# Selective-scan phase: a fourth scan-output buffer, and the upper-channel delta work re-divided between ScalarE and VectorE and spread over finer step slots

A Trainium2 kernel in raw Bass, reviewed for correctness before it was run.

## The reference

~~~python
import numpy as np
import jax
import jax.numpy as jnp
def _softmax(x, axis=-1):
    return jax.nn.softmax(x, axis=axis)
def _gelu(x):
    return jax.nn.gelu(x, approximate=True)
def _silu(x):
    return jax.nn.silu(x)
def _sigmoid(x):
    return jax.nn.sigmoid(x)
def _layernorm(x, axis=-1, eps=1e-5):
    m = jnp.mean(x, axis=axis, keepdims=True)
    v = jnp.var(x, axis=axis, keepdims=True)
    return (x - m) / jnp.sqrt(v + eps)
def _scatter_add(tgt, idx, src, axis=0):
    return tgt.at[idx].add(src)
def _segment_sum(src, seg, n):
    return jax.ops.segment_sum(src, seg, n)
kernel_name = 'mk_conv_attn_hybrid_d2_conv_nhwc96_667c4a'
def setup_inputs(seed: int = 0):
    np.random.seed(seed)
    _w = jnp.asarray
    def _rec_inputs():
        import jax
        import jax.numpy as jnp
        _gk = jax.random.key(seed)
        x = -0.0005963 + 1.001 * jax.random.normal(jax.random.fold_in(_gk, 1), (8, 64, 64, 96), jnp.float32)
        return x
    x = _rec_inputs()
    def _L0_conv_setup():
        import jax, jax.numpy as jnp
        import numpy as np
        B_SZ, H, W, D_MODEL = (8, 64, 64, 96)
        D_INNER, D_STATE, DT_RANK, K = (192, 16, 6, 4)
        def _perms(h_dim, w_dim):
            h = np.arange(h_dim)[:, None]
            w = np.arange(w_dim)[None, :]
            diag = (h * w_dim + (h + w) % w_dim).T.ravel()
            anti = (h * w_dim + (w - h) % w_dim).T.ravel()
            return (jnp.asarray(diag), jnp.asarray(anti), jnp.asarray(np.argsort(diag)), jnp.asarray(np.argsort(anti)))
        def _ss2d(x, in_proj_w, conv_w, conv_b, x_proj_weight, dt_projs_weight, dt_projs_bias, A_logs, Ds, ln_w, ln_b, out_proj_w):
            Bsz, Hh, Ww, _ = x.shape
            L = Hh * Ww
            xz = x @ in_proj_w.T
            xh, z = jnp.split(xz, 2, axis=-1)
            xc = jnp.transpose(xh, (0, 3, 1, 2))
            xc = jax.lax.conv_general_dilated(xc, conv_w, (1, 1), 'SAME', feature_group_count=D_INNER, dimension_numbers=('NCHW', 'OIHW', 'NCHW'))
            xc = jax.nn.silu(xc + conv_b[None, :, None, None])
            diag, anti, inv_d, inv_a = _perms(Hh, Ww)
            xf = xc.reshape(Bsz, D_INNER, L)
            s0 = xf[..., diag]
            s1 = xf[..., anti]
            xs = jnp.stack([s0, s1, s0[..., ::-1], s1[..., ::-1]], axis=1)
            x_dbl = jnp.einsum('bkdl,kcd->bkcl', xs, x_proj_weight)
            dts, Bs, Cs = jnp.split(x_dbl, [DT_RANK, DT_RANK + D_STATE], axis=2)
            dts = jnp.einsum('bkrl,kdr->bkdl', dts, dt_projs_weight)
            delta = jax.nn.softplus(dts + dt_projs_bias[None, :, :, None])
            A = -jnp.exp(A_logs).reshape(K, D_INNER, D_STATE)
            Dk = Ds.reshape(K, D_INNER)
            uL = jnp.moveaxis(xs, -1, 0)
            dL = jnp.moveaxis(delta, -1, 0)
            BL = jnp.moveaxis(Bs, -1, 0)
            CL = jnp.moveaxis(Cs, -1, 0)
            def step(hst, inp):
                u_t, d_t, B_t, C_t = inp
                hst = hst * jnp.exp(d_t[..., None] * A) + (d_t * u_t)[..., None] * B_t[:, :, None, :]
                return (hst, jnp.einsum('bkdn,bkn->bkd', hst, C_t))
            h0 = jnp.zeros((Bsz, K, D_INNER, D_STATE), jnp.float32)
            _, yL = jax.lax.scan(step, h0, (uL, dL, BL, CL))
            ys = jnp.moveaxis(yL, 0, -1) + Dk[None, :, :, None] * xs
            y01 = ys[:, 0:2] + ys[:, 2:4][..., ::-1]
            y = y01[:, 0][..., inv_d] + y01[:, 1][..., inv_a]
            y = jnp.transpose(y, (0, 2, 1))
            mu = y.mean(-1, keepdims=True)
            var = ((y - mu) ** 2).mean(-1, keepdims=True)
            yn = (y - mu) * jax.lax.rsqrt(var + 1e-05) * ln_w + ln_b
            yn = yn.reshape(Bsz, Hh, Ww, D_INNER)
            out = yn * jax.nn.silu(z) @ out_proj_w.T
            return out
        key = jax.random.key(seed)
        ks = jax.random.split(key, 8)
        dt = jnp.exp(jax.random.uniform(ks[5], (K, D_INNER)) * (np.log(0.1) - np.log(0.001)) + np.log(0.001))
        dt = jnp.clip(dt, 0.0001, None)
        inv_dt = dt + jnp.log(-jnp.expm1(-dt))
        return {'x': jax.random.normal(ks[0], (B_SZ, H, W, D_MODEL), jnp.float32), 'in_proj_w': jax.random.normal(ks[1], (2 * D_INNER, D_MODEL), jnp.float32) * D_MODEL ** (-0.5), 'conv_w': jax.random.normal(ks[2], (D_INNER, 1, 3, 3), jnp.float32) * 0.2, 'conv_b': jnp.zeros((D_INNER,), jnp.float32), 'x_proj_weight': jax.random.normal(ks[3], (K, DT_RANK + 2 * D_STATE, D_INNER), jnp.float32) * D_INNER ** (-0.5), 'dt_projs_weight': jax.random.uniform(ks[4], (K, D_INNER, DT_RANK), jnp.float32, -DT_RANK ** (-0.5), DT_RANK ** (-0.5)), 'dt_projs_bias': inv_dt, 'A_logs': jnp.log(jnp.tile(jnp.arange(1, D_STATE + 1, dtype=jnp.float32), (K * D_INNER, 1))), 'Ds': jnp.ones((K * D_INNER,), jnp.float32), 'ln_w': jnp.ones((D_INNER,), jnp.float32), 'ln_b': jnp.zeros((D_INNER,), jnp.float32), 'out_proj_w': jax.random.normal(ks[6], (D_MODEL, D_INNER), jnp.float32) * D_INNER ** (-0.5)}
    _L0_conv_all = _L0_conv_setup()
    _L0_conv_in = {k: v for k, v in _L0_conv_all.items() if k in ('in_proj_w', 'conv_w', 'conv_b', 'x_proj_weight', 'dt_projs_weight', 'dt_projs_bias', 'A_logs', 'Ds', 'ln_w', 'ln_b', 'out_proj_w', )}
    del _L0_conv_all
    def _L1_attn_setup():
        import jax, jax.numpy as jnp
        import numpy as np
        N_HEADS = 6
        key = jax.random.key(seed)
        ks = jax.random.split(key, 5)
        B, N, E = (4, 2048, 96)
        scale = 0.02
        return {'x': jax.random.normal(ks[0], (B, N, E), dtype=jnp.float32), 'Wqkv': jax.random.normal(ks[1], (E, 3 * E), dtype=jnp.float32) * scale, 'bqkv': jax.random.normal(ks[2], (3 * E,), dtype=jnp.float32) * scale, 'Wff': jax.random.normal(ks[3], (E, E), dtype=jnp.float32) * scale, 'bff': jax.random.normal(ks[4], (E,), dtype=jnp.float32) * scale}
    _L1_attn_all = _L1_attn_setup()
    _L1_attn_in = {k: v for k, v in _L1_attn_all.items() if k in ('Wqkv', 'bqkv', 'Wff', 'bff', )}
    del _L1_attn_all
    def _L1_ffn_setup():
        import jax, jax.numpy as jnp
        import numpy as np
        def _float_quantize(x, exp_bits, man_bits):
            bias = 2 ** (exp_bits - 1) - 1
            _, e = jnp.frexp(x)
            e = e - 1
            e = jnp.maximum(e, 1 - bias)
            scale = jnp.exp2((e - man_bits).astype(x.dtype))
            q = jnp.round(x / scale) * scale
            max_val = jnp.asarray((2.0 - 2.0 ** (-man_bits)) * 2.0 ** bias, x.dtype)
            q = jnp.where(jnp.abs(q) > max_val, jnp.sign(q) * jnp.inf, q)
            return jnp.where(x == 0, jnp.zeros_like(x), q)
        EXP_MUL, MAN_MUL = (5, 2)
        EXP_ACC, MAN_ACC = (5, 10)
        q_mul = lambda x: _float_quantize(x, EXP_MUL, MAN_MUL)
        q_acc = lambda x: _float_quantize(x, EXP_ACC, MAN_ACC)
        def _qlinear(x, W, b):
            y = q_acc(jnp.einsum('bsk,nk->bsn', q_mul(x), q_mul(W)))
            return q_acc(y + q_mul(b))
        key = jax.random.key(seed)
        ks = jax.random.split(key, 5)
        n_embd, hidden = (96, 4 * 96)
        B, S = (16, 4096)
        s_in = 1.0 / np.sqrt(n_embd)
        s_h = 1.0 / np.sqrt(hidden)
        return {'x': jax.random.normal(ks[0], (B, S, n_embd), jnp.float32), 'W1': jax.random.normal(ks[1], (hidden, n_embd), jnp.float32) * s_in, 'b1': jax.random.normal(ks[2], (hidden,), jnp.float32) * s_in, 'W2': jax.random.normal(ks[3], (n_embd, hidden), jnp.float32) * s_h, 'b2': jax.random.normal(ks[4], (n_embd,), jnp.float32) * s_h}
    _L1_ffn_all = _L1_ffn_setup()
    _L1_ffn_in = {k: v for k, v in _L1_ffn_all.items() if k in ('W1', 'b1', 'W2', 'b2', )}
    del _L1_ffn_all
    return {
        "x": x,
        "L0_conv_in_proj_w": _L0_conv_in["in_proj_w"],
        "L0_conv_conv_w": _L0_conv_in["conv_w"],
        "L0_conv_conv_b": _L0_conv_in["conv_b"],
        "L0_conv_x_proj_weight": _L0_conv_in["x_proj_weight"],
        "L0_conv_dt_projs_weight": _L0_conv_in["dt_projs_weight"],
        "L0_conv_dt_projs_bias": _L0_conv_in["dt_projs_bias"],
        "L0_conv_A_logs": _L0_conv_in["A_logs"],
        "L0_conv_Ds": _L0_conv_in["Ds"],
        "L0_conv_ln_w": _L0_conv_in["ln_w"],
        "L0_conv_ln_b": _L0_conv_in["ln_b"],
        "L0_conv_out_proj_w": _L0_conv_in["out_proj_w"],
        "L1_attn_Wqkv": _L1_attn_in["Wqkv"],
        "L1_attn_bqkv": _L1_attn_in["bqkv"],
        "L1_attn_Wff": _L1_attn_in["Wff"],
        "L1_attn_bff": _L1_attn_in["bff"],
        "L1_ffn_W1": _L1_ffn_in["W1"],
        "L1_ffn_b1": _L1_ffn_in["b1"],
        "L1_ffn_W2": _L1_ffn_in["W2"],
        "L1_ffn_b2": _L1_ffn_in["b2"],
    }
def reference(x, L0_conv_in_proj_w, L0_conv_conv_w, L0_conv_conv_b, L0_conv_x_proj_weight, L0_conv_dt_projs_weight, L0_conv_dt_projs_bias, L0_conv_A_logs, L0_conv_Ds, L0_conv_ln_w, L0_conv_ln_b, L0_conv_out_proj_w, L1_attn_Wqkv, L1_attn_bqkv, L1_attn_Wff, L1_attn_bff, L1_ffn_W1, L1_ffn_b1, L1_ffn_W2, L1_ffn_b2):
    import jax
    import jax.numpy as jnp
    def _L0_conv_ref(x, in_proj_w, conv_w, conv_b, x_proj_weight, dt_projs_weight, dt_projs_bias, A_logs, Ds, ln_w, ln_b, out_proj_w):
        import jax, jax.numpy as jnp
        import numpy as np
        B_SZ, H, W, D_MODEL = (8, 64, 64, 96)
        D_INNER, D_STATE, DT_RANK, K = (192, 16, 6, 4)
        def _perms(h_dim, w_dim):
            h = np.arange(h_dim)[:, None]
            w = np.arange(w_dim)[None, :]
            diag = (h * w_dim + (h + w) % w_dim).T.ravel()
            anti = (h * w_dim + (w - h) % w_dim).T.ravel()
            return (jnp.asarray(diag), jnp.asarray(anti), jnp.asarray(np.argsort(diag)), jnp.asarray(np.argsort(anti)))
        def _ss2d(x, in_proj_w, conv_w, conv_b, x_proj_weight, dt_projs_weight, dt_projs_bias, A_logs, Ds, ln_w, ln_b, out_proj_w):
            Bsz, Hh, Ww, _ = x.shape
            L = Hh * Ww
            xz = x @ in_proj_w.T
            xh, z = jnp.split(xz, 2, axis=-1)
            xc = jnp.transpose(xh, (0, 3, 1, 2))
            xc = jax.lax.conv_general_dilated(xc, conv_w, (1, 1), 'SAME', feature_group_count=D_INNER, dimension_numbers=('NCHW', 'OIHW', 'NCHW'))
            xc = jax.nn.silu(xc + conv_b[None, :, None, None])
            diag, anti, inv_d, inv_a = _perms(Hh, Ww)
            xf = xc.reshape(Bsz, D_INNER, L)
            s0 = xf[..., diag]
            s1 = xf[..., anti]
            xs = jnp.stack([s0, s1, s0[..., ::-1], s1[..., ::-1]], axis=1)
            x_dbl = jnp.einsum('bkdl,kcd->bkcl', xs, x_proj_weight)
            dts, Bs, Cs = jnp.split(x_dbl, [DT_RANK, DT_RANK + D_STATE], axis=2)
            dts = jnp.einsum('bkrl,kdr->bkdl', dts, dt_projs_weight)
            delta = jax.nn.softplus(dts + dt_projs_bias[None, :, :, None])
            A = -jnp.exp(A_logs).reshape(K, D_INNER, D_STATE)
            Dk = Ds.reshape(K, D_INNER)
            uL = jnp.moveaxis(xs, -1, 0)
            dL = jnp.moveaxis(delta, -1, 0)
            BL = jnp.moveaxis(Bs, -1, 0)
            CL = jnp.moveaxis(Cs, -1, 0)
            def step(hst, inp):
                u_t, d_t, B_t, C_t = inp
                hst = hst * jnp.exp(d_t[..., None] * A) + (d_t * u_t)[..., None] * B_t[:, :, None, :]
                return (hst, jnp.einsum('bkdn,bkn->bkd', hst, C_t))
            h0 = jnp.zeros((Bsz, K, D_INNER, D_STATE), jnp.float32)
            _, yL = jax.lax.scan(step, h0, (uL, dL, BL, CL))
            ys = jnp.moveaxis(yL, 0, -1) + Dk[None, :, :, None] * xs
            y01 = ys[:, 0:2] + ys[:, 2:4][..., ::-1]
            y = y01[:, 0][..., inv_d] + y01[:, 1][..., inv_a]
            y = jnp.transpose(y, (0, 2, 1))
            mu = y.mean(-1, keepdims=True)
            var = ((y - mu) ** 2).mean(-1, keepdims=True)
            yn = (y - mu) * jax.lax.rsqrt(var + 1e-05) * ln_w + ln_b
            yn = yn.reshape(Bsz, Hh, Ww, D_INNER)
            out = yn * jax.nn.silu(z) @ out_proj_w.T
            return out
        return _ss2d(x, in_proj_w, conv_w, conv_b, x_proj_weight, dt_projs_weight, dt_projs_bias, A_logs, Ds, ln_w, ln_b, out_proj_w)
    def _L1_attn_ref(x, Wqkv, bqkv, Wff, bff):
        import jax, jax.numpy as jnp
        import numpy as np
        N_HEADS = 6
        B, N, E = x.shape
        H = N_HEADS
        D = E // H
        qkv = x @ Wqkv + bqkv
        q, k, v = jnp.split(qkv, 3, axis=-1)
        q = q.reshape(B, N, H, D).transpose(0, 2, 1, 3)
        k = k.reshape(B, N, H, D).transpose(0, 2, 1, 3)
        v = v.reshape(B, N, H, D).transpose(0, 2, 1, 3)
        attn = jnp.einsum('bhnd,bhmd->bhnm', q, k) * D ** (-0.5)
        y = jnp.einsum('bhnm,bhmd->bhnd', attn, v)
        y = y.transpose(0, 2, 1, 3).reshape(B, N, E)
        return y @ Wff + bff
    def _L1_ffn_ref(x, W1, b1, W2, b2):
        import jax, jax.numpy as jnp
        import numpy as np
        def _float_quantize(x, exp_bits, man_bits):
            bias = 2 ** (exp_bits - 1) - 1
            _, e = jnp.frexp(x)
            e = e - 1
            e = jnp.maximum(e, 1 - bias)
            scale = jnp.exp2((e - man_bits).astype(x.dtype))
            q = jnp.round(x / scale) * scale
            max_val = jnp.asarray((2.0 - 2.0 ** (-man_bits)) * 2.0 ** bias, x.dtype)
            q = jnp.where(jnp.abs(q) > max_val, jnp.sign(q) * jnp.inf, q)
            return jnp.where(x == 0, jnp.zeros_like(x), q)
        EXP_MUL, MAN_MUL = (5, 2)
        EXP_ACC, MAN_ACC = (5, 10)
        q_mul = lambda x: _float_quantize(x, EXP_MUL, MAN_MUL)
        q_acc = lambda x: _float_quantize(x, EXP_ACC, MAN_ACC)
        def _qlinear(x, W, b):
            y = q_acc(jnp.einsum('bsk,nk->bsn', q_mul(x), q_mul(W)))
            return q_acc(y + q_mul(b))
        h = jax.nn.relu(_qlinear(x, W1, b1))
        y = _qlinear(h, W2, b2)
        return y
    def _gn(v, G=32, eps=1e-5):
        B_, H_, W_, C_ = v.shape
        g = v.reshape(B_, H_, W_, G, C_ // G)
        m = jnp.mean(g, axis=(1, 2, 4), keepdims=True)
        s = jnp.var(g, axis=(1, 2, 4), keepdims=True)
        return ((g - m) / jnp.sqrt(s + eps)).reshape(v.shape)
    def _ln_c(v, eps=1e-6):
        m = jnp.mean(v, axis=-1, keepdims=True)
        s = jnp.var(v, axis=-1, keepdims=True)
        return (v - m) / jnp.sqrt(s + eps)
    def _ln_t(v, eps=1e-5):
        m = jnp.mean(v, axis=-1, keepdims=True)
        s = jnp.var(v, axis=-1, keepdims=True)
        return (v - m) / jnp.sqrt(s + eps)
    def _to_tokens(v):
        B_, H_, W_, C_ = v.shape
        return v.reshape(B_, H_ * W_, C_)
    def _from_tokens(t, like):
        return t.reshape(like.shape)
    x = x + _L0_conv_ref(_gn(x), L0_conv_in_proj_w, L0_conv_conv_w, L0_conv_conv_b, L0_conv_x_proj_weight, L0_conv_dt_projs_weight, L0_conv_dt_projs_bias, L0_conv_A_logs, L0_conv_Ds, L0_conv_ln_w, L0_conv_ln_b, L0_conv_out_proj_w)
    t = _to_tokens(x)
    t = t + _L1_attn_ref(_ln_t(t), L1_attn_Wqkv, L1_attn_bqkv, L1_attn_Wff, L1_attn_bff)
    t = t + _L1_ffn_ref(_ln_t(t), L1_ffn_W1, L1_ffn_b1, L1_ffn_W2, L1_ffn_b2)
    x = _from_tokens(t, x)
    return x
_drawn_inputs = setup_inputs
def setup_inputs(seed=0):
    import zlib
    import numpy as np
    out = dict(_drawn_inputs(seed))
    spreads = {'L0_conv_conv_b': (0.0, 0.1),
     'L0_conv_Ds': (1.0, 0.2),
     'L0_conv_ln_w': (1.0, 0.2),
     'L0_conv_ln_b': (0.0, 0.1)}
    factors = {'L0_conv_x_proj_weight': 2.746,
     'L0_conv_dt_projs_weight': 5.149,
     'L0_conv_dt_projs_bias': 3.288,
     'L0_conv_A_logs': 3.676}
    for name, (base, spread) in spreads.items():
        noise = np.random.default_rng([zlib.crc32(name.encode()), seed]).standard_normal(out[name].shape)
        drawn = base * np.exp(spread * noise) if base else spread * noise
        out[name] = jnp.asarray(drawn.astype(out[name].dtype))
    for name, factor in factors.items():
        out[name] = (out[name] * factor).astype(out[name].dtype)
    return out
~~~

## The kernel before

This version passed the check below.

Parts that the change does not touch are left out, as marked.

~~~python
from contextlib import ExitStack
import concourse.bass as bass
import numpy as np
from concourse import mybir
F32 = mybir.dt.float32
F16 = mybir.dt.float16
BF16 = mybir.dt.bfloat16
F8 = mybir.dt.float8e5
ALU = mybir.AluOpType
ACT = mybir.ActivationFunctionType
AX_X = mybir.AxisListType.X
P = 128
B, H, W, D = 8, 64, 64, 96
L = H * W
DI, NS, RANK, K = 192, 16, 6, 4
DLO, DHI = 128, DI - 128
T = 512
NCH = L // T
GD = P // NS
NBLK = DI // 32
NSTEP = DI // GD // 2
NGRP = 2 * NSTEP
K_ORDER = (0, 2, 1, 3)
ROWS = T // W
TT = L // P
QT = T // P
WP = W + 2
FF = 4 * D
FM = FF // P
HEADS = 6
EPS_GN, EPS_LN = 1e-5, 1e-5
XCLAMP = 30.0
NPH = 5
N_LOADS = 27
N_PREP = 5 + 27
ENGINES = 5
def build(nc, io, out, nb=B):
    ctx = ExitStack()
    with ctx:
        def sb(name, shape, dt=F32):
            return ctx.enter_context(nc.sbuf_tensor(name, shape, dt))
        def sem(name):
            return ctx.enter_context(nc.semaphore(name))
# ... lines 44 to 82 left out
        ARENA = 25600
        arena = sb("arena", [P, ARENA])
        ps = ctx.enter_context(nc.psum_tensor("ps", [P, 8, T], F32))
# ... lines 86 to 131 left out
        XT_AT = ARENA - WP * WP
# ... lines 133 to 139 left out
        w_1 = cvw(FF, D)
        w_2 = cvw(FM * D).rearrange("p (m d) -> p m d", d=D)
        w_b1 = cvw(FM)
        w_b2 = cvw(D)
        w_sp = cvw(4 * P, 3 * 32)
        w_o = cvw(2 * D).rearrange("p (z d) -> p z d", d=D)
        lnw, lnb = cvw(2), cvw(2)
        DUPW = ROWS * 2 * W + 72
        cv = Carve()
        cv(TT * D)
        dup_b = [[cv(DUPW) for _ in range(2)] for _ in range(2)]
        cv = Carve()
        delta_lo, du_lo = cv(T), cv(T)
        mixed = cv(T)
        bc_raw = cv(T)
        rest, rest_du = cv(T), cv(T)
        parts = [cv(3 * T // 2).bitcast(BF16).rearrange("p (c t) -> p c t", t=T) for _ in range(3)]
        packed = [[cv(NBLK * T // 2, 3 * 32).bitcast(BF16).rearrange("p (j t) -> p j t", t=T) for _ in range(2)] for _ in range(2)]
        b_rep = [cv(T) for _ in range(2)]
        c_rep = [cv(T) for _ in range(2)]
        t_e, t_q, t_l = cv(T), cv(T), cv(T)
        RDA, RH, RW = 2, 3, 4
        decay = [cv(2 * T).rearrange("p (a t) -> p a t", t=T) for _ in range(RDA)]
        hst = [cv(2 * T).rearrange("p (a t) -> p a t", t=T) for _ in range(RH)]
        wgt = [cv(2 * T).rearrange("p (a t) -> p a t", t=T) for _ in range(RW)]
        state = cv(NGRP)
        cv = Carve()
        cv(TT * D)
        x1 = cv(TT * D).rearrange("p (t d) -> p t d", d=D)
        dup_d, dup_a, dup_h = ([cv(DUPW) for _ in range(2)] for _ in range(3))
        y_sh = [cv(T, DHI) for _ in range(2)]
        yv = [[cv(T), cv(T, DHI)] for _ in range(2)]
        sqv = [[cv(T), cv(T, DHI)] for _ in range(2)]
        zv = [[cv(T), cv(T, DHI)] for _ in range(2)]
        xn = [cv(T, D) for _ in range(2)]
        scaled = cv(TT * D).rearrange("p (t d) -> p t d", d=D)
        var_t, sd_t, rs_t = cv(TT), cv(TT), cv(TT)
        cv = Carve()
        xa = cv(TT * (D + 1)).rearrange("p (t d) -> p t d", d=D + 1)
        assert cv.at <= TT * D + TT
        cv.at = TT * D
        cv(TT * D)
        cv(64)
# ... lines 183 to 202 left out
        def doubled(ap):
            return ap[:, 0:ROWS * 2 * W].rearrange("p (r w) -> p r w", w=2 * W)
        def seq_rows(ap, r0):
            return ap.rearrange("p (w h) -> p h w", h=H)[:, bass.ds(r0, ROWS), :]
        STEPS = [st for h in range(0, 4, 2) for st in ((h, 0), (h, 1), (h + 1, 0), (h + 1, 1), (h, 2), (h + 1, 2))]
        SUMS = {4: (0, 1), 7: (2, 3), 8: (4,), 9: (5,), 11: (6, 7), 13: (8, 9), 14: (10,), 15: (11,)}
        LO_SUMMED = 10
        def group(s, a):
            i, j = STEPS[s]
            return (2 * j + a) * 4 + i
        def first_part(v):
            return v.bitcast(BF16).rearrange("p (t h) -> p t h", h=2)[:, :, 1]
        class Chunk:
            def __init__(self, b, kk, c, first=False):
                self.b, self.kk, self.c, self.first = b, kk, c, first
                self.k = K_ORDER[kk]
# ... lines 219 to 228 left out
        def chunks(eng, b, body, pre):
            def at(kk, c, par, first=False):
                ch = Chunk(b, kk, c, first)
                ch.par = par
# ... lines 233 to 241 left out
        def _(sp):
# ... lines 243 to 253 left out
            for dst, name in loads:
                sp.dma_start(dst if isinstance(dst, bass.AP) else dst[:, :], io[name]).then_inc(w_loaded, 16)
            for par in range(2):
                sp.sem_inc(stored[par], 16)
# ... lines 258 to 263 left out
            with sp.Fori(0, nb) as b:
# ... lines 265 to 279 left out
                def pre(ch):
# ... lines 281 to 285 left out
                    for v in range(3):
                        if v == 2:
                            replicate(ch)
                        wait_apart(sp, last_du_done if v == 1 else split_last, ch.n(1, 1) if v == 1 else ch.n(2, v // 2 + 1))
                        wait_apart(sp, split_first, ch.n(6, 2 * v + 2))
                        for to, blk, row in moves[v]:
                            sp.dma_start(to[:, blk, :], parts[v][row:row + 32, :, :]).then_inc(packed_in[v], 16)
                chunks(sp, b, lambda ch, nx, kind: pre(nx) if nx else None, pre)
                rendezvous(sp, b, 2)
# ... lines 295 to 306 left out
        def _(pool):
# ... lines 308 to 313 left out
            for t in range(9):
                pool.tensor_tensor(wconv[:, t, 0:DLO], w_in[:, 0:DLO], w_cw[:, t, 0:DLO], ALU.mult).then_inc(w_prep, 1)
                for z in range(2):
                    pool.tensor_tensor(wconv[:, t, DLO + z * DHI:DLO + (z + 1) * DHI], w_in[:, DLO:DI], w_cw[:, t, DLO:DI],
                                       ALU.mult).then_inc(w_prep, 1)
            pool.drain().then_inc(phase_done, 1)
            pool.wait_ge(phase_done, ENGINES)
            with pool.Fori(0, nb) as b:
# ... lines 322 to 325 left out
                def softplus_part(ch, z):
                    pool.wait_ge(sq_done, ch.n(2, z + 1))
                    pool.tensor_tensor(t_q, t_e, t_q, ALU.subtract).then_inc(t_done, 1)
                def times_u(ch):
                    pool.wait_ge(delta_done, ch.n(2, 1))
                    if not ch.first:
                        pool.wait_ge(split_first, ch.n(6, -2))
                    pool.tensor_tensor(du_lo, delta_lo, u_lo[:, ch.dir, bass.ds(ch.t0, T)], ALU.mult).then_inc(du_done, 1)
                def split_du(ch, part):
                    if part == 0:
                        pool.wait_ge(du_done, ch.n(1, 1))
                        pool.tensor_tensor(rest_du, du_lo, first_part(du_lo), ALU.subtract).then_inc(rest_du_done, 1)
                    else:
                        if not ch.first:
                            pool.wait_ge(packed_in[1], ch.n(64, 0))
                        pool.wait_ge(rest_du_done, ch.n(1, 1))
                        pool.tensor_tensor(parts[1][:, 2, :], rest_du, first_part(rest_du), ALU.subtract).then_inc(last_du_done, 1)
                def split_delta(ch):
                    if not ch.first:
                        pool.wait_ge(packed_in[0], ch.n(64, 0))
                    pool.wait_ge(split_rest, ch.n(2, 1))
                    pool.tensor_tensor(parts[0][:, 2, :], rest, first_part(rest), ALU.subtract).then_inc(split_last, 1)
                def pre(ch):
                    softplus_part(ch, 0)
# ... lines 350 to 354 left out
                def body(ch, nx, kind):
                    for s in range(NSTEP):
# ... lines 357 to 359 left out
                        if not (ch.first and s < RW):
                            pool.wait_ge(summed, ch.n(NSTEP, s - RW + 1))
                        pool.tensor_tensor(wgt[s % RW], hst[s % RH], c_rep[ch.par].unsqueeze(1).to_broadcast([P, 2, T]),
                                           ALU.mult).then_inc(weighted, 1)
                        if nx:
                            if s == 1:
# ... lines 366 to 377 left out
                with pool.Fori(0, NCH // 2) as m:
                    for p in range(2):
# ... lines 380 to 382 left out
                        for z in range(2):
                            pool.tensor_tensor(yv[p][z], yv[p][z], zv[p][z], ALU.mult).then_inc(d_g, 1)
                rendezvous(pool, b, 3)
                rendezvous(pool, b, 4)
        @block.scalar
        def _(act):
            act.wait_ge(w_loaded, 16 * N_LOADS)
            act.activation(negA[:], negA[:], ACT.Exp).then_inc(w_act, 1)
            act.wait_ge(w_act, 1)
            act.activation(negA[:], negA[:], ACT.Copy, scale=-1.0).then_inc(w_act, 1)
            act.activation(wz[:, :], w_in[:, DI:2 * DI], ACT.Copy).then_inc(w_act, 1)
            act.activation(nb30[:], dtb[:], ACT.Copy, scale=-1.0, bias=XCLAMP).then_inc(w_act, 1)
            act.sem_inc(conv_silu, 12)
            act.drain().then_inc(phase_done, 1)
            act.wait_ge(phase_done, ENGINES)
            with act.Fori(0, nb) as b:
                for c in range(NCH):
                    act.wait_ge(xpose, b * NCH + c + 1)
                    act.activation(xT_img[:, ROWS * c + 1:ROWS * (c + 1) + 1, 1:W + 1],
                                   bank(c % 2)[0:D, :].rearrange("p (r w) -> p r w", w=W), ACT.Copy).then_inc(xt_copied, 1)
                act.wait_ge(gn_v, b * 5 + 5)
                act.activation(gsm[:, 3:4], gsm[:, 2:3], ACT.Sqrt).then_inc(gn_std, 1)
# ... lines 405 to 417 left out
                    act.wait_ge(conv_done, n * 3 + 3)
                    for par in range(2):
                        act.wait_ge(u_placed, n * 8 + 2 * (par + 3))
                        half = slice(par * DHI, (par + 1) * DHI)
                        src = bank(1)[half, :].rearrange("p (r w) -> p r w", w=W)
                        for to in (slice(0, DHI), slice(DHI, P)):
                            for h in range(2):
                                act.activation(doubled(dup_b[par][1][to, :])[:, :, h * W:(h + 1) * W], src, ACT.Silu, bias=cb[half, 1:2])\
                                    .then_inc(conv_silu, 1)
                rendezvous(act, b, 1)
                act.preload_act_table_set("natural_log_exp_and_others")
                def clamp_exp(ch, z):
                    act.wait_ge(pre_filled, ch.n(2, z + 1))
                    if not (ch.first and z == 0):
                        act.wait_ge(delta_done, ch.n(2, z))
                        act.wait_ge(t_done, ch.n(2, z))
                    act.activation(t_e[:, :], bank(7)[:, :], ACT.Relu, scale=-1.0, bias=nb30[:, z, ch.k:ch.k + 1]).then_inc(relu_done, 1)
                    act.wait_ge(relu_done, ch.n(2, z + 1))
                    act.activation(t_e[:, :], t_e[:, :], ACT.Exp, scale=-1.0, bias=c30[:, :]).then_inc(e_done, 1)
                def square_log(ch, z):
                    act.wait_ge(e_done, ch.n(2, z + 1))
                    act.activation(t_q[:, :], t_e[:, :], ACT.Square, scale=0.5 ** 0.5).then_inc(sq_done, 1)
                    act.activation(t_l[:, :], t_e[:, :], ACT.Ln, bias=one[:, :]).then_inc(ln_done, 1)
                def first_parts(ch, v):
                    if not ch.first:
                        act.wait_ge(packed_in[v], ch.n(64, 0))
                    act.wait_ge(rest_du_done if v == 1 else split_rest, ch.n(1, 1) if v == 1 else ch.n(2, v // 2 + 1))
                    act.activation(parts[v][:, 0, :], first_part((delta_lo, du_lo, mixed)[v]), ACT.Copy).then_inc(split_first, 1)
                    act.activation(parts[v][:, 1, :], first_part((rest, rest_du, rest)[v]), ACT.Copy).then_inc(split_first, 1)
                def copy_bc(ch):
                    act.wait_ge(pre_filled, ch.n(2, 2))
                    if not ch.first:
                        for z in range(2):
                            act.wait_ge(bc_loaded[z], ch.n(16, 0))
                    r = slice(ch.d0, ch.d0 + 2 * NS)
                    act.activation(bc_raw[r, :], bank(7)[r, :], ACT.Copy).then_inc(bc_copied, 1)
                def pre(ch):
                    clamp_exp(ch, 0)
                    square_log(ch, 0)
                    first_parts(ch, 0)
                    first_parts(ch, 1)
                    clamp_exp(ch, 1)
                    copy_bc(ch)
                    square_log(ch, 1)
                    first_parts(ch, 2)
                    decays(ch, 0)
                def save_state(ch, s):
                    act.wait_ge(scan_done, ch.n(NGRP, 2 * s + 2))
                    col = 0 if ch.rev else T - 1
                    act.activation(state[:, 2 * s:2 * s + 2], hst[s % RH][:, :, col], ACT.Copy).then_inc(state_saved, 1)
                def save_y(ch, z):
                    cols = bass.ds(ch.t0, T)
                    y, rows, bk = (((y_d[:, :], y_a)[ch.dir], slice(0, P), 5), (y_hi[:, :], slice(ch.r0, ch.r0 + DHI), 6))[z]
                    act.wait_ge(summed, ch.n(NSTEP, NSTEP if z else LO_SUMMED))
                    act.activation(y[rows, cols], bank(bk)[0:(P, DHI)[z], :], ACT.Copy).then_inc(y_saved, 1)
                def decays(ch, s):
                    if not (ch.first and s < RDA):
                        act.wait_ge(scan_done, ch.n(NGRP, 2 * (s - RDA) + 2))
                    for a in range(2):
                        act.wait_ge(delta_ready, ch.n(NGRP, 2 * s + a + 1))
                        act.activation(decay[s % RDA][:, a, :], bank(3 + a), ACT.Exp,
                                       scale=negA[:, ch.k, group(s, a):group(s, a) + 1]).then_inc(decay_ready, 1)
                def body(ch, nx, kind):
                    for s in range(NSTEP):
                        if s + 1 < NSTEP:
                            decays(ch, s + 1)
                        elif nx:
                            decays(nx, 0)
                        if s == 0:
                            if kind != 0:
                                save_state(Chunk(ch.b, ch.kk, ch.c - 1), NSTEP - 1)
                        elif kind != 2:
                            save_state(ch, s - 1)
                        if s in (2, 4) and not ch.first:
                            kk, c = (ch.kk, ch.c - 1) if kind else (ch.kk - 1, NCH - 1)
                            save_y(Chunk(ch.b, kk, c), s // 4)
                        if nx:
                            if s == 1:
                                clamp_exp(nx, 0)
                            if s == 2:
                                square_log(nx, 0)
                            if s == 5:
                                first_parts(nx, 0)
                                clamp_exp(nx, 1)
                            if s == 6:
                                copy_bc(nx)
                                square_log(nx, 1)
                            if s == 8:
                                first_parts(nx, 1)
                            if s == 11:
                                first_parts(nx, 2)
                    if nx is None:
                        save_y(ch, 0)
                        save_y(ch, 1)
                chunks(act, b, body, pre)
                rendezvous(act, b, 2)
                def double(r):
                    n, p = b * NCH + r, r % 2
                    act.wait_ge(d_y, n * 2 + 2)
                    for dst, src in ((dup_d[p], y_d[:, :]), (dup_a[p], y_a), (dup_h[p], y_hi[:, :])):
                        d3 = dst[:, 0:ROWS * 2 * W].rearrange("p (r w) -> p r w", w=2 * W)
                        for h in range(2):
                            act.activation(d3[:, :, h * W:(h + 1) * W], seq_rows(src, r * ROWS), ACT.Copy).then_inc(d_dup, 1)
                    act.wait_ge(d_dup, n * 6 + 6)
                    act.activation(y_sh[p].rearrange("p (r w) -> p r w", w=W),
                                   rotated(dup_h[p], slice(DHI, P), 2 * W + 1, r * ROWS), ACT.Copy).then_inc(d_shift, 1)
                def save_scaled(r):
                    act.wait_ge(d_out, b * NCH + (r + 1))
                    act.activation(scaled[:, r * QT:(r + 1) * QT, :],
                                   bank(4 * (r % 2) + 1)[:, 0:QT * D].rearrange("p (q d) -> p q d", d=D), ACT.Copy).then_inc(d_scaled, 1)
                double(0)
                for r in range(NCH):
# ... lines 530 to 546 left out
                for ln in range(2):
# ... lines 548 to 551 left out
                    if ln == 0:
                        copies = [(g_sb, 0, D + 1, D + 1), (t1_sb, 1, D + 1, D), (kv_sb, 2, D, D), (n1_sb, 3, D, D), (m_sb, 4, D + 1, D)]
                        for i, (dst, bk, rows, cols) in enumerate(copies):
                            if i in (2, 4):
                                continue
                            act.wait_ge(e_sm, b * 5 + i + 1)
                            act.activation(dst, bank(bk)[0:rows, 0:cols], ACT.Copy).then_inc(e_smc, 1)
                        with act.Fori(0, NCH // 2) as m:
                            for p in range(2):
                                act.wait_ge(e_tp, b * NCH + m * 2 + (p + 1))
                                act.activation(xaT[p], bank(5 + p)[0:D + 1, :], ACT.Copy).then_inc(e_tc, 1)
                    else:
                        with act.Fori(0, NCH // 2) as c2:
                            n = [b * NCH + c2 * 2 + p for p in range(2)]
                            for p in range(2):
                                wait_apart(act, f_tp, n[p] + 1)
                                act.activation(qx[p], bank(5 * p)[0:D, :], ACT.Copy, saturate=False).then_inc(f_qx, 1)
                            for p in range(2):
                                for m in range(FM):
                                    act.wait_ge(f_h, n[p] * FM + m + 1)
                                    act.activation(y16[p][m], bank(1 + m), ACT.Copy).then_inc(f_y16, 1)
                            for p in range(2):
                                act.wait_ge(f_o, n[p] + 1)
                                act.activation(o16[p], bank(6 + p)[:, 0:QT * D].rearrange("p (q d) -> p q d", d=D), ACT.Copy).then_inc(f_o16, 1)
                rendezvous(act, b, 4)
        @block.tensor
        def _(pe):
            pe.wait_ge(w_loaded, 16 * N_LOADS)
            for k in range(K):
# ... lines 581 to 583 left out
                pe.matmul(bank(2 * (k % 2))[:, 0:DI], w_dx[:, k, 0:DLO], w_dt[:, k, :], start=True, stop=True).then_inc(w_fold, 1)
                pe.matmul(bank(2 * (k % 2) + 1)[r0:r0 + DHI, 0:DI], w_dx[:, k, DLO:DI], w_dt[:, k, :], start=True, stop=True).then_inc(w_fold, 1)
            pe.drain().then_inc(phase_done, 1)
            pe.wait_ge(phase_done, ENGINES)
            pe.wait_ge(w_prep, N_PREP)
            with pe.Fori(0, nb) as b:
# ... lines 590 to 635 left out
                def fill(ch, q):
# ... lines 637 to 639 left out
                    if q == 0:
                        pe.wait_ge(packed_in[0], ch.n(64, 64))
                        pe.wait_ge(packed_in[1], ch.n(64, 64))
                    if j == 2:
                        pe.wait_ge(packed_in[2], ch.n(64, 64))
                    if not (ch.first and q < 3):
                        pe.wait_ge(scan_done, ch.n(NGRP, q - 2))
# ... lines 647 to 804 left out
        def _(dve):
            dve.wait_ge(w_loaded, 16 * N_LOADS)
            dve.wait_ge(w_prep, 5)
            for k in range(K):
                r0 = DHI * (k % 2)
                dve.wait_ge(w_fold, 2 * k + 2)
                for bk, xw, r in ((2 * (k % 2), xw_lo, slice(0, P)), (2 * (k % 2) + 1, xw_hi, slice(r0, r0 + DHI))):
                    src = bank(bk)
                    dve.tensor_copy(xw[r, k, 0:DLO], src[r, 0:DLO]).then_inc(w_foldc, 1)
                    dve.tensor_copy(xw[r, k, P + r0:P + r0 + DHI], src[r, DLO:DI]).then_inc(w_foldc, 1)
            dve.tensor_reduce(dsum[:, :], dsk[:], AX_X, ALU.add).then_inc(w_foldc, 1)
            dve.tensor_copy(spread[:].rearrange("p i m -> p (i m)"), w_sp).then_inc(w_foldc, 1)
# ... lines 817 to 820 left out
            for z in range(2):
                r = slice(0, (DLO, DHI)[z])
                for dst, by in ((wo_w, lnw), (wo_b, lnb)):
                    dve.tensor_scalar(dst[r, z, :], w_o[r, z, :], by[r, z:z + 1], None, ALU.mult).then_inc(w_foldc, 1)
            dve.wait_ge(w_foldc, 4 * K + 10)
            dve.tensor_scalar(skip_lo[:, :], ident[:, :], dsum[:, 0:1], None, ALU.mult).then_inc(w_foldc, 1)
            dve.tensor_scalar(skip_hi[:, :], ident[:, 0:DHI], dsum[:, 1:2], None, ALU.mult).then_inc(w_foldc, 1)
            dve.memset(y_hi[:, :], 0.0).then_inc(w_foldc, 1)
            dve.tensor_copy(b1q[:, :], b1q8[:, :]).then_inc(w_foldc, 1)
# ... lines 830 to 834 left out
            with dve.Fori(0, nb) as b:
# ... lines 836 to 840 left out
                dve.wait_ge(gn_v, b * 5 + 1)
                dve.scalar_tensor_tensor(gmv[:, 1:2], gmv[:, 0:1], gmv[:, 0:1], gmv[:, 1:2], ALU.mult, ALU.add).then_inc(gn_v, 1)
                dve.wait_ge(gn_mean, b + 1)
                dve.tensor_copy(gsm[:, 0:2], bank(2)[0:D, 0:2]).then_inc(gn_v, 1)
                dve.wait_ge(gn_v, b * 5 + 3)
                dve.scalar_tensor_tensor(gsm[:, 5:6], gsm[:, 0:1], gsm[:, 0:1], gsm[:, 1:2], ALU.mult, ALU.subtract).then_inc(gn_v, 1)
                dve.wait_ge(gn_v, b * 5 + 4)
                dve.tensor_scalar(gsm[:, 6:7], gsm[:, 5:6], -1.0, EPS_GN, ALU.mult, ALU.add).then_inc(gn_nb2, 1)
                dve.wait_ge(gn_nb2, b * 2 + 1)
                dve.reciprocal(gsm[:, 2:3], gsm[:, 6:7]).then_inc(gn_v, 1)
                dve.wait_ge(gn_std, b + 1)
                dve.tensor_scalar(gsm[:, 7:8], gsm[:, 0:1], -1.0, None, ALU.mult).then_inc(gn_nb2, 1)
                dve.wait_ge(gn_nb2, b * 2 + 2)
                dve.tensor_scalar(gsm[:, 4:5], gsm[:, 7:8], gsm[:, 3:4], None, ALU.mult).then_inc(gn_nb, 1)
                rendezvous(dve, b, 0)
                with dve.Fori(0, NCH // 2) as r2:
# ... lines 857 to 865 left out
                    for par in range(2):
                        h0 = r2 * (2 * ROWS) + par * ROWS
                        anti = W - par * ROWS - r2 * (2 * ROWS)
                        hi = dup_b[par][1]
                        dve.wait_ge(conv_silu, n * 12 + (12 + 4 * (par + 2)))
                        dve.tensor_copy(seq_rows(u_hi[up, :], h0), rotated(hi, up, 2 * W + 1, h0)).then_inc(u_placed, 1)
                        dve.tensor_copy(seq_rows(u_hi[dn, :], h0), rotated(hi, dn, 2 * W - 1, anti)).then_inc(u_placed, 1)
                rendezvous(dve, b, 1)
                def at_least_log(ch, z):
                    if z == 1:
                        dve.wait_ge(bc_copied, ch.n(1, 1))
                    dve.wait_ge(ln_done, ch.n(2, z + 1))
                    dve.scalar_tensor_tensor(t_l, bank(7), dtb[:, z, ch.k:ch.k + 1], t_l, ALU.add, ALU.max).then_inc(m_done, 1)
                def make_delta(ch, z):
                    dve.wait_ge(m_done, ch.n(2, z + 1))
                    dve.wait_ge(t_done, ch.n(2, z + 1))
                    if not ch.first:
                        dve.wait_ge(split_first, ch.n(6, 0))
                        if z == 0:
                            dve.wait_ge(du_done, ch.n(1, 0))
                    if z == 0:
                        dve.tensor_tensor(delta_lo, t_q, t_l, ALU.max).then_inc(delta_done, 1)
                    else:
                        r, d = slice(ch.r0, ch.r0 + DHI), slice(ch.d0, ch.d0 + DHI)
                        dve.tensor_tensor(mixed[r, :], t_q[r, :], t_l[r, :], ALU.max).then_inc(delta_done, 1)
                        dve.wait_ge(delta_done, ch.n(2, 2))
                        dve.tensor_copy(mixed[d, :], mixed[r, :]).then_inc(mixed_done, 1)
                        dve.tensor_tensor(mixed[r, :], mixed[r, :], u_hi[r, bass.ds(ch.t0, T)], ALU.mult).then_inc(mixed_done, 1)
                def split(ch, v):
                    if v == 0:
                        dve.wait_ge(delta_done, ch.n(2, 1))
                    else:
                        dve.wait_ge(mixed_done, ch.n(2, 2))
                    tile = (delta_lo, None, mixed)[v]
                    if not (ch.first and v == 0):
                        dve.wait_ge(split_first, ch.n(6, 0 if v == 0 else 2))
                        dve.wait_ge(split_last, ch.n(2, v // 2))
                    dve.tensor_tensor(rest, tile, first_part(tile), ALU.subtract).then_inc(split_rest, 1)
                    if v == 0:
                        return
                    if not ch.first:
                        dve.wait_ge(packed_in[v], ch.n(64, 0))
                    dve.wait_ge(split_rest, ch.n(2, v // 2 + 1))
                    dve.tensor_tensor(parts[v][:, 2, :], rest, first_part(rest), ALU.subtract).then_inc(split_last, 1)
                def multiply(ch, q):
                    dve.wait_ge(du_ready, ch.n(NGRP, q + 1))
                    if q == 0:
                        dve.wait_ge(bc_loaded[0], ch.n(16, 16))
                    dve.tensor_tensor(bank(q % 3), bank(q % 3), b_rep[ch.par], ALU.mult).then_inc(drive_ready, 1)
                def pre(ch):
                    at_least_log(ch, 0)
                    make_delta(ch, 0)
                    split(ch, 0)
                    at_least_log(ch, 1)
                    make_delta(ch, 1)
                    split(ch, 2)
                    multiply(ch, 0)
                def body(ch, nx, kind):
                    flip = slice(None, None, -1) if ch.rev else slice(None)
                    for s in range(NSTEP):
                        for a in range(2):
                            q = 2 * s + a
                            if q + 1 < NGRP:
                                multiply(ch, q + 1)
                            elif nx:
                                multiply(nx, 0)
                            if a == 0:
                                if not (ch.first and s < RH):
                                    dve.wait_ge(weighted, ch.n(NSTEP, s - RH + 1))
                                if kind == 0:
                                    if s >= RH:
                                        dve.wait_ge(state_saved, ch.saved(s - RH + 1))
                                elif kind == 1:
                                    dve.wait_ge(state_saved, ch.saved(ch.c * NSTEP + (s - RH + 1)))
                                else:
                                    dve.wait_ge(state_saved, ch.saved(min(ch.c * NSTEP + s - RH + 1, (NCH - 1) * NSTEP)))
                            dve.wait_ge(decay_ready, ch.n(NGRP, q + 1))
                            dve.wait_ge(drive_ready, ch.n(NGRP, q + 1))
                            dve.tensor_tensor_scan(hst[s % RH][:, a, flip], decay[s % RDA][:, a, flip], bank(q % 3)[:, flip],
                                                   0.0 if kind == 0 else state[:, q:q + 1], ALU.mult, ALU.add).then_inc(scan_done, 1)
                        if nx:
                            if s == 3:
                                at_least_log(nx, 0)
                            if s == 4:
                                make_delta(nx, 0)
                                split(nx, 0)
                            if s == 8:
                                at_least_log(nx, 1)
                            if s == 9:
                                make_delta(nx, 1)
                            if s == 10:
                                split(nx, 2)
                chunks(dve, b, body, pre)
                rendezvous(dve, b, 2)
                wait_apart(dve, x_loaded, (b * 2 + 2) * (16 * NCH))
                r3 = lambda v: v.rearrange("p (r w) -> p r w", w=W)
                def unrotate(r):
                    n, p = b * NCH + r, r % 2
                    dve.wait_ge(d_dup, n * 6 + 6)
                    dve.tensor_tensor(r3(yv[p][0]), rotated(dup_d[p], slice(0, P), 2 * W - 1, W - r * ROWS),
                                      rotated(dup_a[p], slice(0, P), 2 * W + 1, r * ROWS), ALU.add).then_inc(d_y, 1)
                    dve.wait_ge(d_shift, n + 1)
                    dve.tensor_tensor(r3(yv[p][1]), rotated(dup_h[p], slice(0, DHI), 2 * W - 1, W - r * ROWS), r3(y_sh[p]), ALU.add).then_inc(d_y, 1)
                    dve.wait_ge(d_mean, n + 1)
                    for z in range(2):
                        dve.tensor_tensor(yv[p][z], yv[p][z], bank(4 * p)[0:(P, DHI)[z], :], ALU.subtract).then_inc(d_cen, 1)
                def collect(r):
                    n, p = b * NCH + r, r % 2
                    dve.wait_ge(d_var, n + 1)
                    dve.tensor_copy(var_t[:, r * QT:(r + 1) * QT], bank(4 * p + 3)[:, 0:QT]).then_inc(d_varc, 1)
                    dve.wait_ge(d_out, n + 1)
                    dve.tensor_tensor(x1[:, r * QT:(r + 1) * QT, :], bank(4 * p + 2)[:, 0:QT * D].rearrange("p (q d) -> p q d", d=D),
                                      xtok[:, r * QT:(r + 1) * QT, :], ALU.add).then_inc(d_x1, 1)
# ... lines 979 to 987 left out
                dve.wait_ge(d_rs, b * 2 + 1)
                dve.tensor_tensor(scaled, scaled, wide(rs_t), ALU.mult).then_inc(d_rs, 1)
                dve.wait_ge(d_rs, b * 2 + 2)
                dve.wait_ge(d_x1, b * NCH + NCH)
                dve.tensor_tensor(x1, x1, scaled, ALU.add)
                rendezvous(dve, b, 3)
                for ln in range(2):
# ... lines 995 to 998 left out
                    dve.wait_ge(e_v, v0 + 1)
                    dve.tensor_scalar(sm[2], sm[0], 1.0 / D, None, ALU.mult).then_inc(e_v1, 1)
                    dve.wait_ge(e_v1, b * 2 + ln + 1)
                    dve.tensor_tensor(cen, x1, wide(sm[2]), ALU.subtract).then_inc(e_v, 1)
                    dve.wait_ge(e_sqr, b * 2 + ln + 1)
                    dve.tensor_reduce(sm[0], xa[:, :, 0:D], AX_X, ALU.add).then_inc(e_v, 1)
                    dve.wait_ge(e_sd, b * 2 + ln + 1)
                    dve.reciprocal(sm[3], sm[1]).then_inc(e_v, 1)
                    dve.wait_ge(e_v, v0 + 4)
                    dve.tensor_tensor(xa[:, :, 0:D], cen, wide(sm[3]), ALU.mult).then_inc(e_xa, 1)
                    if ln == 0:
                        dve.wait_ge(e_sm, b * 5 + 3)
                        dve.tensor_tensor(kv_sb, bank(2)[0:D, 0:D], hmask[:, :], ALU.mult).then_inc(e_smc, 1)
                        dve.wait_ge(e_sm, b * 5 + 5)
                        dve.tensor_copy(m_sb[0:D, :], bank(4)[0:D, 0:D])
# ... lines 1014 to 1020 left out
                    else:
                        with dve.Fori(0, NCH // 2) as c2:
                            n = [b * NCH + c2 * 2 + p for p in range(2)]
                            for p in range(2):
                                for m in range(FM):
                                    dve.wait_ge(f_y16, n[p] * FM + m + 1)
                                    dve.tensor_scalar(h16[p][m], y16[p][m], b1q[:, m:m + 1], 0.0, ALU.add, ALU.max).then_inc(f_h16, 1)
                                for m in range(FM):
                                    wait_apart(dve, f_h16, n[p] * FM + m + 1)
# ... lines 1030 to 1033 left out
                            for p in range(2):
                                dve.wait_ge(f_s16, n[p] + 1)
                                dve.wait_ge(stored[p], b * (8 * NCH) + c2 * 16 + 16)
                                dve.tensor_tensor(fin[p], s16[p], x1[:, bass.ds(c2 * (2 * QT) + p * QT, QT), :], ALU.add).then_inc(f_fin, 1)
                rendezvous(dve, b, 4)
def layouts(a):
# ... lines 1040 to 1059 left out
    return {
# ... lines 1061 to 1065 left out
        "w_in": win.T, "cw": np.tile(cw.reshape(DI, 9).T.reshape(1, -1), (D, 1)),
# ... lines 1067 to 1075 left out
        "b1": a["L1_ffn_b1"].reshape(FM, P).T, "b2": np.tile(a["L1_ffn_b2"][None], (P, 1)),
    }
def kernel(**inputs):
# ... lines 1079 to 1082 left out
    for name, a in layouts({n: np.asarray(v) for n, v in inputs.items()}).items():
        a = np.ascontiguousarray(a)
        arrays["in_" + name] = a
        io[name] = nc.dram_tensor("in_" + name, a.shape, mybir.dt.from_np(a.dtype), kind="ExternalInput").ap()
    out = nc.dram_tensor("out_tokens", (B, L, D), F32, kind="ExternalOutput").ap()
# ... lines 1088 to 1091 left out
~~~

## The change

The change gives the scan output ring `hst` a fourth buffer, so that VectorE's scans can run further ahead of the weighting and the state saves. It also takes the cross-partition copy of the upper delta rows off VectorE. Delta now stays in `t_l`, ScalarE's `other_rows` copies it to the other half of `mixed`, and VectorE's `mix_du` writes delta times u into the first half. The next chunk's VectorE work is cut into single instructions placed after individual scans, to avoid long gaps between scans.

~~~diff
--- before.py
+++ after.py
@@ -157,9 +157,9 @@
         packed = [[cv(NBLK * T // 2, 3 * 32).bitcast(BF16).rearrange("p (j t) -> p j t", t=T) for _ in range(2)] for _ in range(2)]
         b_rep = [cv(T) for _ in range(2)]
         c_rep = [cv(T) for _ in range(2)]
         t_e, t_q, t_l = cv(T), cv(T), cv(T)
-        RDA, RH, RW = 2, 3, 4
+        RDA, RH, RW = 2, 4, 4
         decay = [cv(2 * T).rearrange("p (a t) -> p a t", t=T) for _ in range(RDA)]
         hst = [cv(2 * T).rearrange("p (a t) -> p a t", t=T) for _ in range(RH)]
         wgt = [cv(2 * T).rearrange("p (a t) -> p a t", t=T) for _ in range(RW)]
         state = cv(NGRP)
@@ -435,16 +435,23 @@
                     act.wait_ge(relu_done, ch.n(2, z + 1))
                     act.activation(t_e[:, :], t_e[:, :], ACT.Exp, scale=-1.0, bias=c30[:, :]).then_inc(e_done, 1)
                 def square_log(ch, z):
                     act.wait_ge(e_done, ch.n(2, z + 1))
+                    if not (ch.first and z == 0):
+                        act.wait_ge(mixed_done, ch.n(2, 0))
                     act.activation(t_q[:, :], t_e[:, :], ACT.Square, scale=0.5 ** 0.5).then_inc(sq_done, 1)
                     act.activation(t_l[:, :], t_e[:, :], ACT.Ln, bias=one[:, :]).then_inc(ln_done, 1)
                 def first_parts(ch, v):
                     if not ch.first:
                         act.wait_ge(packed_in[v], ch.n(64, 0))
                     act.wait_ge(rest_du_done if v == 1 else split_rest, ch.n(1, 1) if v == 1 else ch.n(2, v // 2 + 1))
                     act.activation(parts[v][:, 0, :], first_part((delta_lo, du_lo, mixed)[v]), ACT.Copy).then_inc(split_first, 1)
                     act.activation(parts[v][:, 1, :], first_part((rest, rest_du, rest)[v]), ACT.Copy).then_inc(split_first, 1)
+                def other_rows(ch):
+                    act.wait_ge(delta_done, ch.n(2, 2))
+                    if not ch.first:
+                        act.wait_ge(split_last, ch.n(2, 0))
+                    act.activation(mixed[ch.d0:ch.d0 + DHI, :], t_l[ch.r0:ch.r0 + DHI, :], ACT.Copy).then_inc(mixed_done, 1)
                 def copy_bc(ch):
                     act.wait_ge(pre_filled, ch.n(2, 2))
                     if not ch.first:
                         for z in range(2):
@@ -458,8 +465,9 @@
                     first_parts(ch, 1)
                     clamp_exp(ch, 1)
                     copy_bc(ch)
                     square_log(ch, 1)
+                    other_rows(ch)
                     first_parts(ch, 2)
                     decays(ch, 0)
                 def save_state(ch, s):
                     act.wait_ge(scan_done, ch.n(NGRP, 2 * s + 2))
@@ -503,8 +511,10 @@
                                 copy_bc(nx)
                                 square_log(nx, 1)
                             if s == 8:
                                 first_parts(nx, 1)
+                            if s == 10:
+                                other_rows(nx)
                             if s == 11:
                                 first_parts(nx, 2)
                     if nx is None:
                         save_y(ch, 0)
@@ -885,13 +895,14 @@
                             dve.wait_ge(du_done, ch.n(1, 0))
                     if z == 0:
                         dve.tensor_tensor(delta_lo, t_q, t_l, ALU.max).then_inc(delta_done, 1)
                     else:
-                        r, d = slice(ch.r0, ch.r0 + DHI), slice(ch.d0, ch.d0 + DHI)
-                        dve.tensor_tensor(mixed[r, :], t_q[r, :], t_l[r, :], ALU.max).then_inc(delta_done, 1)
-                        dve.wait_ge(delta_done, ch.n(2, 2))
-                        dve.tensor_copy(mixed[d, :], mixed[r, :]).then_inc(mixed_done, 1)
-                        dve.tensor_tensor(mixed[r, :], mixed[r, :], u_hi[r, bass.ds(ch.t0, T)], ALU.mult).then_inc(mixed_done, 1)
+                        r = slice(ch.r0, ch.r0 + DHI)
+                        dve.tensor_tensor(t_l[r, :], t_q[r, :], t_l[r, :], ALU.max).then_inc(delta_done, 1)
+                def mix_du(ch):
+                    r = slice(ch.r0, ch.r0 + DHI)
+                    dve.wait_ge(delta_done, ch.n(2, 2))
+                    dve.tensor_tensor(mixed[r, :], t_l[r, :], u_hi[r, bass.ds(ch.t0, T)], ALU.mult).then_inc(mixed_done, 1)
                 def split(ch, v):
                     if v == 0:
                         dve.wait_ge(delta_done, ch.n(2, 1))
                     else:
@@ -900,14 +911,13 @@
                     if not (ch.first and v == 0):
                         dve.wait_ge(split_first, ch.n(6, 0 if v == 0 else 2))
                         dve.wait_ge(split_last, ch.n(2, v // 2))
                     dve.tensor_tensor(rest, tile, first_part(tile), ALU.subtract).then_inc(split_rest, 1)
-                    if v == 0:
-                        return
+                def last_mixed(ch):
                     if not ch.first:
-                        dve.wait_ge(packed_in[v], ch.n(64, 0))
-                    dve.wait_ge(split_rest, ch.n(2, v // 2 + 1))
-                    dve.tensor_tensor(parts[v][:, 2, :], rest, first_part(rest), ALU.subtract).then_inc(split_last, 1)
+                        dve.wait_ge(packed_in[2], ch.n(64, 0))
+                    dve.wait_ge(split_rest, ch.n(2, 2))
+                    dve.tensor_tensor(parts[2][:, 2, :], rest, first_part(rest), ALU.subtract).then_inc(split_last, 1)
                 def multiply(ch, q):
                     dve.wait_ge(du_ready, ch.n(NGRP, q + 1))
                     if q == 0:
                         dve.wait_ge(bc_loaded[0], ch.n(16, 16))
@@ -917,9 +927,11 @@
                     make_delta(ch, 0)
                     split(ch, 0)
                     at_least_log(ch, 1)
                     make_delta(ch, 1)
+                    mix_du(ch)
                     split(ch, 2)
+                    last_mixed(ch)
                     multiply(ch, 0)
                 def body(ch, nx, kind):
                     flip = slice(None, None, -1) if ch.rev else slice(None)
                     for s in range(NSTEP):
@@ -942,20 +954,25 @@
                             dve.wait_ge(decay_ready, ch.n(NGRP, q + 1))
                             dve.wait_ge(drive_ready, ch.n(NGRP, q + 1))
                             dve.tensor_tensor_scan(hst[s % RH][:, a, flip], decay[s % RDA][:, a, flip], bank(q % 3)[:, flip],
                                                    0.0 if kind == 0 else state[:, q:q + 1], ALU.mult, ALU.add).then_inc(scan_done, 1)
-                        if nx:
-                            if s == 3:
-                                at_least_log(nx, 0)
-                            if s == 4:
-                                make_delta(nx, 0)
-                                split(nx, 0)
-                            if s == 8:
-                                at_least_log(nx, 1)
-                            if s == 9:
-                                make_delta(nx, 1)
-                            if s == 10:
-                                split(nx, 2)
+                            if nx:
+                                if (s, a) == (3, 1):
+                                    at_least_log(nx, 0)
+                                if (s, a) == (4, 0):
+                                    make_delta(nx, 0)
+                                if (s, a) == (4, 1):
+                                    split(nx, 0)
+                                if (s, a) == (8, 1):
+                                    at_least_log(nx, 1)
+                                if (s, a) == (10, 0):
+                                    make_delta(nx, 1)
+                                if (s, a) == (10, 1):
+                                    mix_du(nx)
+                                if (s, a) == (11, 0):
+                                    split(nx, 2)
+                                if (s, a) == (11, 1):
+                                    last_mixed(nx)
                 chunks(dve, b, body, pre)
                 rendezvous(dve, b, 2)
                 wait_apart(dve, x_loaded, (b * 2 + 2) * (16 * NCH))
                 r3 = lambda v: v.rearrange("p (r w) -> p r w", w=W)
~~~

## The check

The check is the build for the chip, then a run in the instruction-level simulator with its race detector on. The run must end, and the outputs must be finite and agree with the reference within bounds. The ways it can end:

A. it passes
B. a data race: two accesses to the same memory (SBUF, PSUM or DRAM) that nothing orders, a PSUM bank conflict among them
C. a semaphore race: a wait that different increments can meet, or an increment or clear that is not ordered with a wait and can change what the wait sees
D. deadlock or hang: instructions wait on each other for ever, whether the build finds the cycle, the simulator stops, or the run times out
E. NaN or inf turns up in an output or on the way
F. wrong values: finite, but they differ from the reference by more than the check allows
G. a read of memory that was never written or still holds another tile's data, or an access out of bounds
H. the build refuses the kernel: no space, an operand or instruction that the hardware rules do not allow, or a check of the builder such as low-precision accumulation
I. the chip stops the program with an error

## The review, before the run

**Space.** With RH = 4 the visible scan carve sums to 3072 + 2304 + 6144 + 2048 + 1536 + 2048 + 4096 + 4096 + 24 = 25368 words. ARENA is 25600, so it fits. The old layout (24344 words) already ran past `XT_AT` = 21244, so covering more of the conv image in this phase is nothing new.

**hst ring.** NSTEP = 12 is a multiple of 4, so slots line up across chunks.
- Slot s was last used four steps back. `weighted` at `s - RH + 1` covers the Pool read.
- For kind 1 at s = 0, `state_saved` must reach c·12−3, which is exactly the saves through step 8 of the previous chunk.
- Step 11's deferred save (slot 3) is demanded at s = 3 with c·12. ScalarE performs it at s = 0.
- Kind 2 caps at 84, the number of saves a direction makes. Kind 0 follows a chunk that saves nothing.
- The scan's read of `state` needs (c−1)·12+s+1 saves, and c·12+s−3 are guaranteed.

**t_l.** It now lives until both `mix_du` and `other_rows` have read it. The next writer is Ln in `square_log`, which now waits `mixed_done` at `ch.n(2, 0)`, both increments of the previous chunk. For z = 1 of the same chunk, `clamp_exp` has already waited for the z = 0 `delta_done`. Both readers wait `delta_done` at `ch.n(2, 2)`.

**mixed.** `mix_du` writes rows r and `other_rows` writes rows d, 64 + 64 = 128, with the same values as before.
- `split(ch, 2)` reads all rows after `mixed_done` at `ch.n(2, 2)`.
- Before overwriting, `other_rows` waits `split_last` at `ch.n(2, 0)`, which follows VectorE's old read.
- ScalarE's own old read is ordered through `split_first` in `make_delta` and then `delta_done`. `mix_du` inherits the same wait.

**Semaphore counts.** `mixed_done` still gains 2 per chunk, now from two engines in either order, but every wait asks for a multiple of 2. Neither engine can post for the next chunk early: `other_rows(nx)` needs VectorE's later `delta_done`. `split_last` stays strictly alternating. Pool's `split_delta(nx)` needs `split(nx, 0)`, which has waited for the previous `last_mixed`.

**rest and parts.** `split(nx, 2)` waits for the ScalarE and Pool reads of `rest`. `last_mixed` waits `split_rest`, and `packed_in[2]` from the previous DMA.

**Deadlock.**
- ScalarE at s = 10 issues `decays(ch, 11)` and `save_state(ch, 9)` before it blocks in `other_rows`. VectorE reaches `make_delta(nx, 1)` after scan (10,0), which needs only the decays from s = 9.
- `split(nx, 2)` at (11,0) then finds `mixed_done`. ScalarE's `first_parts(nx, 2)` at s = 11 follows it.
- `last_mixed(nx)` now falls after `multiply(nx, 0)`. That multiply needs `packed_in[0]`, `packed_in[1]` and `bc_loaded[0]`. SP calls `replicate(ch)` before waiting for the last split, and PE asks for `packed_in[2]` only when j == 2, first at q = 8. There is no cycle.

**Least trusted place.** `make_delta(nx, 0)` moved from after scan (4,1) to after (4,0) and waits `t_done`. If Pool ran `softplus_part(nx, 0)` only at its own s = 4, after weighting a step that needs scan (4,1), the two would lock. That code is left out. However, Pool's list for nx opens with `if s == 1:`, and every other Pool job for nx depends on that softplus part, so it should sit there. Its input comes from ScalarE at s = 2. The z = 1 part only moved later, so it is safe.

**Hardware rules and numerics.** `other_rows` moves 64 rows between partition halves on ScalarE, as the conv code already does. Copy is already used under the loaded table set. `mix_du`'s SBUF inputs start in the same quadrant, which the Trainium skill's VectorE page asks for. PSUM bank 7 accesses keep their order, and no arithmetic changes.

Chances: A 84, B 5, C 2, D 5, E 0.5, F 1.5, G 0.5, H 1, I 0.5.

Forecast: A

## The result

The version passed the check.

## Why

The run passed, so no race, deadlock or wrong value appeared under the check. The visible lines explain most of it.

**The `hst` ring.** NSTEP is 12, a multiple of RH = 4, so a slot's previous user in the scan is four steps back, across chunks too. Pool's read is covered by `dve.wait_ge(weighted, ch.n(NSTEP, s - RH + 1))`. For a middle chunk at s = 0, `ch.saved(ch.c * NSTEP + (s - RH + 1))` asks for 12c − 3 saves. Those run exactly through step 8 of the previous chunk, the last user of slot 0.

A depth of 5 would have broken this. Slot 0 would last belong to step 10, while the wait at s = 0 would reach only step 7. It would also not fit: the visible carve is 25368 words, 232 below ARENA, and one more `hst` buffer takes 1024.

**`t_l` as the home of delta.** It has two readers after `make_delta`: `mix_du` on VectorE and `other_rows` on ScalarE. The next write is Ln in `square_log`, behind `act.wait_ge(mixed_done, ch.n(2, 0))`. A second path orders it as well. ScalarE runs `first_parts(ch, 2)` before it starts the next chunk, and that waits for `split_rest` at `ch.n(2, 2)`. VectorE posts that count only after `mix_du` and after waiting for both `mixed_done` increments.

**`mixed_done` from two engines.** Every visible wait asks for an even total, so posting order within a chunk does not matter. An early post for the next chunk would matter, and neither engine can make one:

- `other_rows(nx)` needs the second `delta_done` of nx, which VectorE posts after its previous `mix_du`.
- `mix_du(nx)` follows `ln_done` of nx, which ScalarE posts after its previous `other_rows`.

A wait at `ch.n(2, 1)` in `split` would have been met by either increment, possibly with half of `mixed` unfinished.

**The interlock around step 10.** In code order, ScalarE at s = 10 issues `decays(ch, s + 1)`, then `save_state`, then `other_rows(nx)`. VectorE runs scan (10,0), then `make_delta(nx, 1)`. That scan needs decays issued at ScalarE's s = 9, so nothing ScalarE still has to issue keeps VectorE from posting the `delta_done` ScalarE awaits.

With `other_rows(nx)` at s = 8, ScalarE would wait before issuing step 10's decays and VectorE could never reach `make_delta(nx, 1)`. With it after `first_parts(nx, 2)`, ScalarE would wait for `split_rest` while VectorE's `split` waited for `mixed_done`. Both are deadlocks by reading; neither was run.

**`last_mixed` after `multiply(nx, 0)`.** The multiply depends on `packed_in[0]`, `packed_in[1]` and `bc_loaded[0]`. PE asks for `packed_in[2]` only under `if j == 2:`, first at q = 8 in STEPS, and SP calls `replicate(ch)` before its wait for the last split. So nothing needed at q = 0 depends on `last_mixed`.

**What stays open.** Pool's slots for nx and most of PE's fill are left out. The earlier `make_delta(nx, 0)` after scan (4,0) is therefore settled by the pass and not by a visible line. Whether the new wait in `square_log` was needed by the race detector was not run, nor whether the change saves time.

## On a chip

No run on a chip is shown, so speed and real engine timing are open. The Trainium skill's VectorE page warns that with no semaphore between two consecutive Vector instructions a same-engine read after write can be stale; the code puts one between `make_delta` and `mix_du` with `dve.wait_ge(delta_done, ch.n(2, 2))`.

## The review in hindsight

The forecast was right. Two steps decided it: counting the ring, where 12c − 3 was matched to step 8 of the previous chunk, and placing `other_rows` on ScalarE's side after `decays(ch, 11)` but before `first_parts(nx, 2)`.

It put its doubt in a fair place. The `t_done` wait moved before scan (4,1), and the Pool line that answers it is left out. It inferred the placement from `if s == 1:` and said so.

One omission: the review gives the new `mixed_done` wait in `square_log` as what protects `t_l`. It did not mention that `first_parts(ch, 2)`, earlier in ScalarE's program, already waits for `split_rest` at `ch.n(2, 2)`, which comes after both reads. The conclusion stands, but a reader could take the new wait for the only protection.

## What to carry to other kernels

When a ring gets deeper, check that the step count per pass is still a multiple of the depth, and recompute every wait that names the depth at the first steps of the next pass. When work moves to another engine, list the readers of the buffer whose life became longer and find the path from each to the next write. If a semaphore now has two producers that can post in either order, check that waits ask for the full sum and that neither producer can run a round ahead. For each cross-engine wait inserted into a step list, check that everything the other engine needs to reach its post was issued earlier in that list.
